# A change to a kernel

A Trainium2 kernel in Tile for eight cores. Each change is traced through the code before it is run; then its result is given, and at the end why.

## The inputs

From the reference program:

~~~python
kernel_name = 'mk_audio_tower_d1_tok_audfeat512_r4_853c15'
~~~

The reference program's inputs, by name, type and shape, before any split over the cores:

~~~text
x: bfloat16 [8, 64, 1000]
L0_tok_W1: bfloat16 [202, 808]
L0_tok_b1: bfloat16 [808]
L0_tok_W2: bfloat16 [808, 128]
L0_tok_b2: bfloat16 [128]
L0_attn_A: bfloat16 [32, 32]
L0_attn_B: bfloat16 [32, 128]
L0_attn_C: bfloat16 [128, 32]
L0_attn_D: bfloat16 [128]
L0_attn_log_dt: bfloat16 [128]
L0_attn_W_out: bfloat16 [128, 128]
L0_attn_b_out: bfloat16 [128]
L0_ffn_Wuz: bfloat16 [256, 128]
L0_ffn_buz: bfloat16 [256]
L0_ffn_Wwz: bfloat16 [256, 256]
L0_ffn_bwz: bfloat16 [256]
L0_ffn_Wur: bfloat16 [256, 128]
L0_ffn_bur: bfloat16 [256]
L0_ffn_Wwr: bfloat16 [256, 256]
L0_ffn_bwr: bfloat16 [256]
L0_ffn_Wu: bfloat16 [256, 128]
L0_ffn_bu: bfloat16 [256]
L0_ffn_Ww: bfloat16 [256, 256]
L0_ffn_bw: bfloat16 [256]
L0_ffn_Wo: bfloat16 [128, 256]
L0_ffn_bo: bfloat16 [128]
~~~

## The kernel

This version passes the check below. Parts that the changes do not touch are left out, as marked.

~~~python
import numpy as np
import ml_dtypes
import concourse.bass as bass
import concourse.tile as tile
from concourse import mybir
from concourse.masks import make_identity
DT = mybir.dt
AF = mybir.ActivationFunctionType
OP = mybir.AluOpType
# ... lines 10 to 16 stand in the diff
    out = []
    for _ in range(n):
        out.append(2 / (1 + a))
        r = (1 - a) / (1 + a)
        a = 1 - r * r
    return out
def input_shard_spec():
    return {"x": (("core_a", "core_b", "hbm"), None, None)}
def _dft_table():
    n = np.arange(200)[:, None].astype(np.float64)
    k = np.arange(101)[None, :].astype(np.float64)
    ph = 2 * np.pi * ((n * k) % 200) / 200
# ... lines 29 to 39 left out
def kernel(tc, ins, outs):
    nc = tc.nc
    from contextlib import ExitStack
    with ExitStack() as es:
        sb = es.enter_context(tc.sbuf_pool(name="sb", bufs=1))
        def T(shape, dt, name):
            return sb.tile(shape, dt, name=name)
        mm = nc.tensor.matmul
        V, A_, G = nc.vector, nc.scalar, nc.gpsimd
        table = nc.inline_tensor(_dft_table(), name="dfttab")
        tab = T([128, 808], BF, "tab")
        x_sb = T([128, 3, 256], BF, "x_sb")
        xr = ins["x"][:, :, :].flatten().rearrange("(t p) -> t p", p=200)
        ld = T([128, 128], BF, "ld")
        a_bf = T([32, 32], BF, "a_bf")
        b_bf = T([32, 128], BF, "b_bf")
# ... lines 56 to 58 left out
        w1b = T([101, 808], BF, "w1b")
        w2 = T([101, 8, 128], BF, "w2")
        b2bc = T([128, 128], BF, "b2bc")
        bobc = T([128, 128], BF, "bobc")
# ... lines 63 to 68 left out
        ab16, an16 = T([102, L], F16, "ab16"), T([101, L], F16, "an16")
        ones = T([128, 128], BF, "ones")
        nhalf = T([128, 1], F32, "nhalf")
        tiny = T([128, 1], F32, "tiny")
        G.memset(nhalf[:], -0.5)
        G.memset(tiny[:], 1e-30)
        idt, id16, id32 = T([128, 128], BF, "idt"), T([128, 128], F16, "id16"), T([32, 32], F32, "id32")
        idb = idt[:]
# ... lines 77 to 112 left out
        U = pk.tile([128, 512], F32, name="U")
        X = pk.tile([128, 512], F32, name="X")
        pro = ExitStack()
        pp = pro.enter_context(tc.psum_pool(name="pp", bufs=1))
        pR, pP, pRE, pIM, pH0, pH1 = [pp.tile([128, 512], F32, name="q" + n) for n in ("R", "P", "RE", "IM", "H0", "H1")]
        PB, gates = {}, []
        def swap():
            pro.close()
            ps = es.enter_context(tc.psum_pool(name="ps", bufs=1))
            for k in "rcz":
                b = ps.tile([128, 2, 512], F32, name="g" + k)
                gates.append(b)
                PB[k] = (b[:, 0, :], b[:, 1, :])
        plan = []
        def op(eng, dur, fn, r, w, pr, rel=0.0):
            plan.append((eng, dur, fn, tuple(r.split()), tuple(w.split()), pr, rel))
        e, dts, mh = T([128, 128], F32, "e"), T([128, 1], F32, "dts"), T([128, 1], F32, "mh")
# ... lines 130 to 141 stand in the diff
        V.memset(BbT[:], 0.0)
        def vop(dur, fn, r, w, pr=0, rel=0.0):
            op("DVE", dur, fn, r, w, pr, rel)
        def pop(dur, fn, r, w, pr=0, rel=0.0):
            op("PE", dur, fn, r, w, pr, rel)
        def aop(dur, fn, r, w, pr=0, rel=0.0):
# ... lines 148 to 156 stand in the diff
        aop(0.08, lambda: A_.activation(Msq[:], M[:], AF.Square, accum_out=ss[:]), "M", "ss")
        aop(0.06, lambda: A_.activation(ss[:], ss[:], AF.Ln), "ss tbl", "ss")
        aop(0.06, lambda: A_.activation(Dr[:], ss[:], AF.Exp, scale=-0.5), "ss tbl", "Dr")
        vop(0.07, lambda: V.tensor_scalar(mh[:], dts[:], 1.0 / 128, None, op0=OP.mult), "dts", "mh", 3)
        vop(0.085, lambda: V.tensor_scalar(I2[:], id32[:], 2.0, None, op0=OP.mult), "id32", "I2", 3)
        for k in range(1, NDBL + 1):
            gop(0.1, lambda k=k: G.tensor_scalar(cI[:, k, :], id32[:], float(1 - mu[k]), None, op0=OP.mult), "id32", f"cI{k}", 3, 10.6)
        vop(0.146, lambda: V.tensor_scalar(Mq[:], M[:], Dr[:, 0:1], None, op0=OP.mult), "M Dr", "Mq")
        vop(0.1, lambda: V.transpose(MqT[:], Mq[:]), "Mq", "MqT")
        pop(0.107, lambda: mm(qR, MqT[:], MqT[:], start=True, stop=True), "MqT", "qR")
        vop(0.1, lambda: V.scalar_tensor_tensor(Rm[0][:], qR, -mu[0] / 32, id32[:], op0=OP.mult, op1=OP.add), "qR id32", "R0")
        vop(0.1, lambda: V.tensor_tensor(Pm[0][:], Rm[0][:], id32[:], op=OP.add), "R0 id32", "P0")
        def upd(k):
# ... lines 170 to 181 left out
        P = Pm[NDBL % 2]
        pn = f"P{NDBL % 2}"
        pB = pR[:, 64:96]
        pop(0.107, lambda: mm(qR, Mq[:], P[:], start=True, stop=True), "Mq " + pn, "qR")
        pop(0.107, lambda: mm(qP, P[:], Mq[:], start=True, stop=True), "Mq " + pn, "qP")
        vop(0.098, lambda: V.tensor_scalar(Xm[:], qR, gain, None, op0=OP.mult), "qR", "Xm")
        vop(0.098, lambda: V.tensor_scalar(XT[:], qP, gain, None, op0=OP.mult), "qP", "XT")
# ... lines 189 to 198 stand in the diff
        g16 = T([101, 8, L], F16, "g16")
        h = T([128, 3, 128], F32, "h")
# ... lines 201 to 207 stand in the diff
            st = T([128, 6], F32, "st" + nm)
            ag = T([128, 2], F32, "ag" + nm)
            rs = T([128, 1], F32, "rs" + nm)
            ve = T([128, 1], F32, "ve" + nm)
            sl = slice(p0, p0 + n)
            ops = [
                lambda: V.bn_stats(st[sl, :], src),
                lambda: V.bn_aggr(ag[sl, :], st[sl, :]),
                lambda: V.tensor_scalar(ve[sl, :], ag[sl, 1:2], 1e-5, None, op0=OP.add),
                lambda: G.tensor_tensor(rs[sl, :], ve[sl, :], nhalf[sl, :], op=OP.pow),
# ... lines 218 to 233 stand in the diff
                return f[nm, self.q][:]
            def N(self, names):
                if self.q:
                    names = names.replace("pRE", "pH0").replace("pIM", "pH1")
                return " ".join(x if x in ("pRE", "pIM", "pH0", "pH1", "X", "tbl") else f"{x}.{self.q}" for x in names.split())
# ... lines 239 to 259 stand in the diff
                go("DVE", 0.065 + self.n / 960, lambda: V.tensor_tensor(F("s"), F("re2"), F("im2"), op=OP.add), "re2 im2", "s")
                go("ACT", d, lambda: A_.activation(F("xa"), RE, AF.Abs), "pRE", "xa")
            def root(self):
                F, go = self.F, self.go
                d, dv = 0.095 + self.n / 1200, 0.065 + self.n / 960
                go("ACT", d, lambda: A_.activation(F("ls"), F("s"), AF.Ln, bias=tiny[:101, 0:1]), "s tbl", "ls")
                go("ACT", d - 0.045, lambda: A_.activation(F("r"), F("ls"), AF.Exp, scale=0.5), "ls tbl", "r")
                go("DVE", dv, lambda: V.tensor_tensor(F("den"), F("r"), F("xa"), op=OP.add), "r xa", "den")
                go("ACT", d - 0.045, lambda: A_.activation(F("ls"), F("den"), AF.Ln), "den tbl", "ls")
# ... lines 269 to 359 stand in the diff
        WDT, WCT = T([128, 128], F16, "WDT"), T([128, 128], F16, "WCT")
        V.memset(WCT[:], 0.0)
        d32 = T([128, 1], F32, "d32")
        def wprep(k, rel):
            for ih in range(2):
                for oh in range(2):
                    op("PE", 0.107, lambda ih=ih, oh=oh: nc.tensor.transpose(xb[:, ih * 256 + oh * 128:ih * 256 + oh * 128 + 128], wn[k][:, oh, ih * 128:(ih + 1) * 128], idb), "", "X", 3, rel)
            for ih in range(2):
                op("ACT", 0.264, lambda ih=ih: A_.activation(W[k][:, ih, :], xb[:, ih * 256:(ih + 1) * 256], AF.Copy), "X", f"W{k}{ih}", 3)
        def uprep(rel):
            for i, k in enumerate("rzc"):
                for oh in range(2):
                    op("PE", 0.107, lambda i=i, k=k, oh=oh: nc.tensor.transpose(xb[:, i * 256 + oh * 128:i * 256 + oh * 128 + 128], un[k][:, oh, :], idb), "", "X", 3, rel)
            for i in range(3):
                op("ACT", 0.264, lambda i=i: A_.activation(UW[:, i, :], xb[:, i * 256:(i + 1) * 256], AF.Copy), "X", f"UW{i}", 3)
        def oprep(rel):
            for kh in range(2):
                op("PE", 0.107, lambda kh=kh: nc.tensor.transpose(xb[:, kh * 128:kh * 128 + 128], won[:, kh * 128:(kh + 1) * 128], idb), "", "X", 3, rel)
            op("PE", 0.107, lambda: nc.tensor.transpose(xb[:, 256:384], wout[:], idb), "", "X", 3, rel)
            op("ACT", 0.158, lambda: A_.activation(wtT[:], xb[:, 256:384], AF.Copy), "X", "wtT", 3)
            op("ACT", 0.264, lambda: A_.activation(WoT[:].rearrange("p a b -> p (a b)"), xb[:, 0:256], AF.Copy), "X", "WoT", 3)
            op("POOL", 0.124, lambda: G.tensor_copy(d32[:], d_bf[:]), "", "d32", 3, rel)
# ... lines 382 to 415 stand in the diff
            lw, rd = {}, {}
            for i, (eng, dur, fn, r, w, pr, rel) in enumerate(plan):
                for x in r:
                    if x in lw:
                        deps[i].add((lw[x], 1))
                for x in w:
# ... lines 422 to 432 left out
            end, free, order = {}, dict.fromkeys(lat, 0.0), []
            todo, last = list(range(n)), False
            while todo:
                cand = []
                for i in todo:
                    if all(d in end for d, _ in deps[i]):
                        eng, dur, fn, r, w, pr, rel = plan[i]
                        t = max([rel, free[eng]] + [end[d] + (0.0 if plan[d][0] == eng and (eng == "PE" or not raw) else lat[plan[d][0]] + (0.1 if pr else 0.0)) for d, raw in deps[i]])
                        cand.append((t, pr, i))
                t0, p0, i0 = min(cand)
# ... lines 443 to 447 left out
                eng, dur = plan[i][0], plan[i][1]
# ... lines 449 to 457 left out
        S = T([128, 384], F16, "S")
# ... lines 459 to 469 left out
        om, cv = four("om"), four("cv")
# ... lines 471 to 475 left out
        h1 = T([128, 3, 128], F32, "h1")
        x2 = [T([128, 128], F16, f"x2_{i}") for i in range(2)]
        for t in x2:
            zero(t[:], 0.135)
        x2T = [T([128, 64], F16, f"x2T_{i}") for i in range(2)]
# ... lines 481 to 489 left out
        def ssm_act(k):
            if k < L:
                A_.activation(S[:, k:k + 1], U[:, k:k + 1], AF.Tanh)
        def bulk(ci, which):
            t0, t1 = CHUNKS[ci]
            for i, k in enumerate("rzc"):
                if k not in which:
                    continue
                for m in range(2):
                    bk = PB[k][m]
                    st = (k, m) not in started
# ... lines 501 to 555 stand in the diff
                A_.activation(hs16[:, :, t0:t1], hist[:, t0 + 1:t1 + 1, :].rearrange("p t (m i) -> p m t i", i=2)[:, :, :, 1], AF.Copy)
            def om_a():
                for kh in range(2):
                    mm(X[:, 128:256], hs16[:, kh, j * 128:(j + 1) * 128], WoT[:, kh, :], start=(kh == 0), stop=False)
            def om_b():
                mm(X[:, 128:256], ones[:], boP[:], start=False, stop=True)
            def sg():
# ... lines 563 to 598 stand in the diff
                if t > 0:
                    for kh in range(2):
                        for m in range(2):
                            wmm(PB["r"], t, WS, kh, m, c16[b][:, kh:kh + 1])
                    ssm_act(cur)
                    cur += 1
# ... lines 605 to 625 left out
                run(t, "pe0")
                ssm_mm(cur)
                if t > 0:
                    for m in range(2):
                        for kh in range(2):
# ... lines 631 to 637 stand in the diff
                run(t, "pe")
                if t < L - 1:
                    run(t, "dve")
                    V.tensor_scalar(WS[:, 0, 0:192], W["r"][:, 0, 0:192], om[a][:, 0, 1:2], None, op0=OP.mult)
                    V.tensor_scalar(WS[:, 1, :], W["r"][:, 1, :], om[a][:, 1, 1:2], None, op0=OP.mult)
                    for kh in range(2):
                        for m in range(2):
                            wmm(PB["r"], t + 1, W["r"], kh, m, vp[a][:, kh, 0:1])
                    wmm(PB["z"], t + 1, W["z"], 0, 0, vp[a][:, 0, 0:1])
                else:
# ... lines 648 to 659 stand in the diff
            cc.remote_dma_broadcast_einops(every[:], mine[:].rearrange("p a b -> p (a b)"), remote_sem=recv, repeat="R p f -> S p R f")
            cc.wait_inc(recv, 16, acquire=[every[:]])
        out = outs[0]
        ev = every[:].rearrange("p r (j d) -> p r j d", j=3)
        for j in range(2):
            (nc.sync if j else nc.scalar).dma_start(out=out[:, j * 128:(j + 1) * 128, :].rearrange("r p d -> p r d"), in_=ev[:, :, j, :])
        nc.sync.dma_start(out=out[:, 256:320, :].rearrange("r p d -> p r d"), in_=ev[:64, :, 2, :])
~~~

## The check

Each version is built for the chip and then run in the instruction-level simulator with its race detector on. The run must end, and the outputs must be finite and agree with the reference within bounds. A version can fail by a data race, a semaphore race, a deadlock, NaN or inf, wrong values, a read of memory that it has not written, or a refusal by the build. The simulator fills memory that was never written with NaN and refuses most reads of bytes that still belong to an earlier tile. Tile gives a tile its slot at its first write; tiles of one tag take their slots in the order in which the code first writes them, while other ready work may be reordered; a deadlock over slots is found when the kernel is built.

## Change 1, to the kernel above

~~~diff
--- before.py
+++ after.py
@@ -10,7 +10,8 @@
 ET = mybir.EngineType
 F32, F16, BF = DT.float32, DT.float16, DT.bfloat16
 L = 320
-CHUNKS = [(0, 8), (8, 16), (16, 24), (24, 40), (40, 72), (72, 128), (128, 192), (192, 256), (256, 320)]
+CHUNKS = [(0, 8), (8, 12), (12, 18), (18, 28), (28, 48), (48, 88), (88, 128), (128, 192), (192, 256), (256, 320)]
+PARTS = [(0, 64), (64, 128), (128, 256), (256, 320)]
 NDBL = 11
 PI = float(np.pi)
 def _mu(n, a=3e-6):
@@ -130,12 +131,13 @@
         ldc, ah, cI = T([128, 128], F32, "ldc"), T([32, 32], F32, "ah"), T([32, NDBL + 1, 32], F32, "cI")
         mu = _mu(NDBL + 1)
         gain = float(np.prod(mu)) / 32
-        M, Msq, Mq, MqT, Xm, XT, Zm, invT = [T([32, 32], F32, n) for n in ("M", "Msq", "Mq", "MqT", "Xm", "XT", "Zm", "invT")]
+        M, Msq, Mq, MqT, Xm, XT, Zm = [T([32, 32], F32, n) for n in ("M", "Msq", "Mq", "MqT", "Xm", "XT", "Zm")]
         ss, Dr = T([32, 1], F32, "ss"), T([32, 1], F32, "Dr")
         Rm = [T([32, 32], F32, f"Rm{i}") for i in range(3)]
         Pm = [T([32, 32], F32, f"Pm{i}") for i in range(2)]
         AbT, BbT = T([128, 128], F16, "AbT"), T([128, 128], F16, "BbT")
-        b32 = T([32, 128], F32, "b32")
+        bs16, bsT, iT16, v16, Dr2 = T([32, 128], F16, "bs16"), T([128, 32], F16, "bsT"), T([32, 128], F16, "iT16"), T([32, 64], F16, "v16"), T([32, 1], F32, "Dr2")
+        V.memset(iT16[:], 0.0)
         qR, qP = pR[:32, 0:32], pP[:32, 0:32]
         AX = mybir.AxisListType.X
         V.memset(AbT[:], 0.0)
@@ -148,9 +150,8 @@
             op("ACT", dur, fn, r, w, pr, rel)
         def gop(dur, fn, r, w, pr=0, rel=0.0):
             op("POOL", dur, fn, r, w, pr, rel)
-        gop(0.23, lambda: G.tensor_copy(b32[:], b_bf[:]), "", "b32", 3, 16.0)
         aop(0.1, lambda: A_.preload_act_table_set("natural_log_exp_and_others"), "", "tbl", 0, 8.8)
-        vop(0.1, lambda: V.tensor_scalar(ldc[:], ld[:], float(np.log(1e-4)), 0.0, op0=OP.max, op1=OP.min), "", "ldc", 0, 11.9)
+        vop(0.1, lambda: V.tensor_scalar(ldc[:], ld[:], float(np.log(1e-4)), 0.0, op0=OP.max, op1=OP.min), "", "ldc", 0, 12.1)
         aop(0.2, lambda: A_.activation(e[:], ldc[:], AF.Exp, accum_out=dts[:]), "ldc tbl", "dts")
         vop(0.1, lambda: V.tensor_scalar(ah[:], a_bf[:], -0.5 / 128, None, op0=OP.mult), "", "ah", 0, 12.3)
         vop(0.163, lambda: V.scalar_tensor_tensor(M[:], ah[:], dts[:32, 0:1], id32[:], op0=OP.mult, op1=OP.add), "ah dts id32", "M")
@@ -189,10 +190,15 @@
         pop(0.107, lambda: mm(qR, MqT[:], Xm[:], start=True, stop=True), "MqT Xm", "qR")
         vop(0.102, lambda: V.tensor_tensor(Zm[:], I2[:], qR, op=OP.subtract), "I2 qR", "Zm")
         pop(0.107, lambda: mm(qP, Zm[:], XT[:], start=True, stop=True), "Zm XT", "qP")
-        vop(0.158, lambda: V.tensor_scalar(invT[:], qP, Dr[:, 0:1], None, op0=OP.mult), "qP Dr", "invT")
-        pop(0.107, lambda: mm(pB, b32[:], invT[:], start=True, stop=True), "b32 invT", "qR")
-        vop(0.102, lambda: V.scalar_tensor_tensor(AbT[:32, 0:32], invT[:], 2.0, id32[:], op0=OP.mult, op1=OP.subtract), "invT id32", "AbT")
-        vop(0.158, lambda: V.tensor_scalar(BbT[:, 0:32], pB, mh[:, 0:1], None, op0=OP.mult), "qR mh", "BbT")
+        vop(0.098, lambda: V.tensor_copy(iT16[:, 0:32], qP), "qP", "iT")
+        vop(0.158, lambda: V.scalar_tensor_tensor(AbT[:32, 0:32], qP, Dr2[:, 0:1], id32[:], op0=OP.mult, op1=OP.subtract), "qP Dr2 id32", "AbT")
+        vop(0.07, lambda: V.tensor_scalar(Dr2[:], Dr[:], 2.0, None, op0=OP.mult), "Dr", "Dr2", 3)
+        gop(0.5, lambda: G.tensor_scalar(bs16[:], b_bf[:], Dr[:, 0:1], mh[:32, 0:1], op0=OP.mult, op1=OP.mult), "Dr mh", "bs", 2, 16.0)
+        bx = X[:, 0:16].bitcast(F16)
+        pop(0.107, lambda: nc.tensor.transpose(bx, bs16[:], id16[:32, :32]), "bs", "X", 2)
+        aop(0.08, lambda: A_.activation(bsT[:], bx, AF.Copy), "X", "bsT", 2)
+        pop(0.107, lambda: mm(pR[:, 64:96], bs16[:], iT16[:, 0:32], start=True, stop=True), "bs iT", "qR", 3)
+        vop(0.1, lambda: V.tensor_copy(BbT[:, 0:32], pR[:, 64:96]), "qR", "BbT", 3)
         xT = T([128, 2, 384], BF, "xT")
         xb = X[:, :].bitcast(BF)
         ub = U[:, :].bitcast(BF)
@@ -201,7 +207,6 @@
         hb2 = T([128, 3, 128], F32, "hb2")
         x1 = T([128, 3, 128], F16, "x1")
         x1T = T([128, 384], F16, "x1T")
-        nj = (128, 128, 64)
         def layernorm(dst, src, nm, eng=None):
             n = src.shape[0]
             p0 = src.base_partition() if callable(src.base_partition) else src.base_partition
@@ -218,16 +223,16 @@
                 lambda: (eng or V).tensor_scalar(dst, src, ag[sl, 0:1], rs[sl, 0:1], op0=OP.subtract, op1=OP.mult),
             ]
             return ops
-        slices = ((0, 128, (0,)), (128, L, (1, 2)))
+        slices = ((0, 64), (64, L))
         f = {}
-        for q, (a, b, js) in enumerate(slices):
+        for q, (a, b) in enumerate(slices):
             for n in ("re2", "im2", "xa", "sx", "sy", "s", "r", "den", "rec", "ls", "w", "at", "iq", "m", "q0"):
                 f[n, q] = T([101, b - a], F32, f"{n}_{q}")
         class Tok:
             def __init__(self, q):
                 self.q = q
-                self.a, self.b, self.js = slices[q]
-                self.pr = 1
+                self.a, self.b = slices[q]
+                self.pr = (1, 2)[q]
                 self.n = self.b - self.a
                 self.RE, self.IM = ((pRE, pIM), (pH0, pH1))[q][0][:101, 0:self.n], ((pRE, pIM), (pH0, pH1))[q][1][:101, 0:self.n]
             def F(self, nm):
@@ -239,21 +244,22 @@
             def go(self, kind, dur, fn, r, w, rel=0.0, pr=None):
                 op(kind, dur, fn, self.N(r), self.N(w), self.pr if pr is None else max(pr, 0), rel)
             def front(self):
-                q, a, b, js, F, RE, IM, go = self.q, self.a, self.b, self.js, self.F, self.RE, self.IM, self.go
-                o, n, g, bk, bn = (0, 128, 128, xb, "X") if q == 0 else (0, 192, 96, ub, "U")
+                q, a, b, F, RE, IM, go = self.q, self.a, self.b, self.F, self.RE, self.IM, self.go
+                n = self.n
+                bk, bn, js = ((xb, "X", ((0, 0, 128),)), (ub, "U", ((0, 0, 128), (1, 128, 96), (2, 224, 96))))[q]
                 def tr():
-                    for i, j in enumerate(js):
+                    for j, o, g in js:
                         for kh in range(2):
-                            nc.tensor.transpose(bk[:, o + kh * n + i * g:o + kh * n + i * g + g], x_sb[:g, j, kh * 128:kh * 128 + 128], idb[:g, :g])
+                            nc.tensor.transpose(bk[:, kh * 320 + o:kh * 320 + o + g], x_sb[:g, j, kh * 128:kh * 128 + 128], idb[:g, :g])
                 def dftmm(dst, i, c):
                     kh, j = c // 2, c % 2
                     mm(dst, dft[:, kh, j, i, :], xT[:, kh, a:b], start=(c == 0), stop=(c == 3))
-                op("PE", 0.214 * len(js), tr, "", bn, 0, (11.4, 11.9)[q])
-                op("ACT", 0.05 + n * 2 / 1200, lambda: A_.activation(xT[:, :, a:a + n], bk[:, o:o + 2 * n].rearrange("p (k c) -> p k c", k=2), AF.Copy), bn, f"xT.{q}", 0)
+                op("PE", 0.214 * len(js), tr, "", bn, 0, (11.4, 12.1)[q])
+                op("ACT", 0.05 + n * 2 / 1200, lambda: A_.activation(xT[:, :, a:a + n], bk[:, 0:640].rearrange("p (k c) -> p k c", k=2)[:, :, a:b], AF.Copy), bn, f"xT.{q}", 0)
                 for c in range(4):
-                    go("PE", self.n / 1200, lambda c=c: dftmm(RE, 0, c), "xT", "pRE", 12.0, pr=-1)
+                    go("PE", self.n / 1200, lambda c=c: dftmm(RE, 0, c), "xT", "pRE", 12.0, pr=0)
                 for c in range(4):
-                    go("PE", self.n / 1200, lambda c=c: dftmm(IM, 1, c), "xT", "pIM", pr=-1)
+                    go("PE", self.n / 1200, lambda c=c: dftmm(IM, 1, c), "xT", "pIM", pr=0)
                 d = 0.05 + self.n / 1200
                 go("ACT", d, lambda: A_.activation(F("re2"), RE, AF.Square), "pRE", "re2")
                 go("ACT", d, lambda: A_.activation(F("im2"), IM, AF.Square), "pIM", "im2")
@@ -269,91 +275,77 @@
                 go("ACT", d - 0.045, lambda: A_.activation(F("rec"), F("ls"), AF.Exp, scale=-1.0), "ls tbl", "rec")
             def mid(self):
                 q, a, b, F, RE, IM, go = self.q, self.a, self.b, self.F, self.RE, self.IM, self.go
-                d, dv, dp = 0.145 + self.n / 1200, 0.065 + self.n / 960, (0.41, 0.546)[q]
-                go("ACT", d, lambda: A_.activation(F("sx"), RE, AF.Sign, bias=tiny[:101, 0:1]), "pRE", "sx", pr=2)
-                go("DVE", dv, lambda: V.tensor_tensor(F("iq"), IM, F("sx"), op=OP.mult), "pIM sx", "iq", pr=2)
+                d, dv, dp = 0.145 + self.n / 1200, 0.065 + self.n / 960, (0.23, 0.71)[q]
+                go("ACT", d, lambda: A_.activation(F("sx"), RE, AF.Sign, bias=tiny[:101, 0:1]), "pRE", "sx", pr=1 + 2 * q)
+                go("DVE", dv, lambda: V.tensor_tensor(F("iq"), IM, F("sx"), op=OP.mult), "pIM sx", "iq", pr=1 + 2 * q)
                 go("DVE", dv, lambda: V.tensor_tensor(F("w"), F("iq"), F("rec"), op=OP.mult), "iq rec", "w")
-                go("ACT", d, lambda: A_.activation(F("sy"), IM, AF.Sign, bias=tiny[:101, 0:1]), "pIM", "sy", pr=2)
-                go("POOL", dp, lambda: G.tensor_tensor(F("m"), F("sy"), F("sx"), op=OP.mult), "sx sy", "m", pr=2)
-                go("POOL", dp, lambda: G.tensor_tensor(F("q0"), F("sy"), F("m"), op=OP.subtract), "sy m", "q0", pr=2)
-                go("ACT", d - 0.05, lambda: A_.activation(ab16[0:101, a:b], F("r"), AF.Copy, scale=1.0 / 32), "r", "ab16", pr=1 + q)
+                go("ACT", d, lambda: A_.activation(F("sy"), IM, AF.Sign, bias=tiny[:101, 0:1]), "pIM", "sy", pr=1 + 2 * q)
+                go("POOL", dp, lambda: G.tensor_tensor(F("m"), F("sy"), F("sx"), op=OP.mult), "sx sy", "m", pr=1 + 2 * q)
+                go("POOL", dp, lambda: G.tensor_tensor(F("q0"), F("sy"), F("m"), op=OP.subtract), "sy m", "q0", pr=1 + 2 * q)
+                go("ACT", d - 0.05, lambda: A_.activation(ab16[0:101, a:b], F("r"), AF.Copy, scale=1.0 / 32), "r", "ab16", pr=1 + 2 * q)
             def arc(self):
                 a, b, F, go = self.a, self.b, self.F, self.go
                 d, dv = 0.095 + self.n / 1200, 0.065 + self.n / 960
-                go("ACT", d, lambda: A_.activation(F("at"), F("w"), AF.Arctan), "w tbl", "at", pr=1 + self.q)
-                go("DVE", dv, lambda: V.scalar_tensor_tensor(an16[:, a:b], F("q0"), PI / 4, F("at"), op0=OP.mult, op1=OP.add), "q0 at", "an16", pr=1 + self.q)
+                go("ACT", d, lambda: A_.activation(F("at"), F("w"), AF.Arctan), "w tbl", "at", pr=3 * self.q)
+                go("DVE", dv, lambda: V.scalar_tensor_tensor(an16[:, a:b], F("q0"), PI / 4, F("at"), op0=OP.mult, op1=OP.add), "q0 at", "an16", pr=3 * self.q)
             def w1(self):
                 a, b = self.a, self.b
                 for m in range(8):
                     bi = m % 4
-                    bn = ("pRE", "pIM", "pH0", "pH1")[bi]
-                    pm = (pRE, pIM, pH0, pH1)[bi][:101, 0:b - a]
+                    bn = ("pRE", "pIM", "U", "X")[bi]
+                    pm = (pRE, pIM, U, X)[bi][:101, 0:b - a]
                     er = T([101, b - a], F32, f"er{m}")
-                    op("PE", self.n * 2 / 1200, lambda m=m, pm=pm: w1mm(m, 0, pm), f"ab16.0 an16.0 w1b", bn, 1)
-                    op("ACT", 0.05 + self.n / 1200, lambda pm=pm, er=er: w1erf(er, pm), bn + " tbl", f"er{m}", 1)
-                    op("DVE", 0.065 + self.n / 960, lambda m=m, pm=pm, er=er: w1g(m, 0, er, pm), f"er{m} {bn}", f"g{m}", 1)
-        def w1mm(m, q, pm, parts=(0, 1)):
-            a, b = slices[q][:2]
+                    op("PE", self.n * 2 / 1200, lambda m=m, pm=pm: w1mm(m, a, b, pm), "ab16.0 an16.0 w1b", bn, 1)
+                    op("ACT", 0.05 + self.n / 1200, lambda pm=pm, er=er: w1erf(er[:], pm), bn + " tbl", f"er{m}", 1)
+                    op("DVE", 0.065 + self.n / 960, lambda m=m, pm=pm, er=er: w1g(m, a, b, er[:], pm), f"er{m} {bn}", f"g{m}", 1)
+        def w1mm(m, a, b, pm, parts=(0, 1)):
             if 0 in parts:
                 mm(pm, w1a[:, m * 101:(m + 1) * 101], ab16[:, a:b], start=True, stop=False)
             if 1 in parts:
                 mm(pm, w1b[:, m * 101:(m + 1) * 101], an16[:, a:b], start=False, stop=True)
         def w1erf(er, pm):
-            A_.activation(er[:], pm, AF.Erf, scale=float(32 / np.sqrt(2)))
-        def w1g(m, q, er, pm):
-            a, b = slices[q][:2]
-            V.scalar_tensor_tensor(g16[:, m, a:b], er[:], 1.0, pm, op0=OP.add, op1=OP.mult)
-        erl = [T([101, 192], F32, f"erl{i}") for i in range(2)]
-        def w1_loop(m0, m1):
-            its = [[] for _ in range(2 * (m1 - m0) + 2)]
-            for m in range(m0, m1):
-                pm = X[:101, 256 * (m % 2):256 * (m % 2) + 192]
-                i = 2 * (m - m0)
-                its[i].append(("pe", lambda m=m, pm=pm: w1mm(m, 1, pm, (0,))))
-                its[i + 1].append(("pe", lambda m=m, pm=pm: w1mm(m, 1, pm, (1,))))
-                its[i + 2].append(("act1", lambda m=m, pm=pm: w1erf(erl[m % 2], pm)))
-                its[i + 3].append(("dve0", lambda m=m, pm=pm: w1g(m, 1, erl[m % 2], pm)))
-            return its
-        def w2_loop(j):
-            n = nj[j]
-            ph = X[:n, 0:128]
-            tb = X[:, 256:320].bitcast(F16)
-            ln = layernorm(x1[:n, j, :], h[:n, j, :], f"a{j}", G)
-            cols = slice(j * 128, j * 128 + n)
-            def w2mm(m):
-                mm(ph, g16[:, m, cols], w2[:, m, :], start=(m == 0), stop=(m == 7))
-            return [
-                [("pe", lambda: (w2mm(0), w2mm(1)))],
-                [("pe", lambda: (w2mm(2), w2mm(3)))],
-                [("pe0", lambda: (w2mm(4), w2mm(5))), ("pe", lambda: (w2mm(6), w2mm(7)))],
-                [("dve0", lambda: V.scalar_tensor_tensor(h[:n, j, :], ph, 16.0, b2bc[:n, :], op0=OP.mult, op1=OP.add))],
-                [("dve0", ln[0]), ("dve", ln[1]), ("pool", lambda: G.tensor_tensor(hb2[:n, j, :], h[:n, j, :], bobc[:n, :], op=OP.add))],
-                [("dve0", ln[2]), ("pool", ln[3])],
-                [("pool", ln[4])],
-                [("pe", lambda: nc.tensor.transpose(tb[:, 0:n], x1[:n, j, :], id16[:n, :n]))],
-                [("act1", lambda: A_.activation(x1T[:, cols], tb[:, 0:n], AF.Copy)), ("pe", lambda: (uB(j * 128, j * 128 + n), hb_mm(j)))],
-                [("dve0", lambda: hb_add(j))],
-            ]
-        def w2ln(j):
-            n = nj[j]
-            q = min(j, 1)
-            pr = (1, 4, 4)[j]
-            ph = (pH0, pH1, pRE)[j][:n, 384:512]
-            bn = ("pH0", "pH1", "pRE")[j]
-            tb = (U, X, X)[j][:, 448:512].bitcast(F16)
-            tn = "UXX"[j]
+            A_.activation(er, pm, AF.Erf, scale=float(32 / np.sqrt(2)))
+        def w1g(m, a, b, er, pm):
+            V.scalar_tensor_tensor(g16[:, m, a:b], er, 1.0, pm, op0=OP.add, op1=OP.mult)
+        class Part:
+            def __init__(self, i):
+                self.a, self.b = PARTS[i]
+                self.j = self.a // 128
+                self.o = self.j * 128
+                self.p0, self.p1 = self.a - self.o, self.b - self.o
+                self.sl = slice(self.p0, self.p1)
+                self.ln = layernorm(x1[self.sl, self.j, :], h[self.sl, self.j, :], f"a{i}")
+            def w2mm(self, ph, m):
+                mm(ph[:self.p1, :], g16[:, m, self.o:self.b], w2[:, m, :], start=(m == 0), stop=(m == 7))
+            def hop(self, ph):
+                V.scalar_tensor_tensor(h[self.sl, self.j, :], ph[self.sl, :], 16.0, b2bc[self.sl, :], op0=OP.mult, op1=OP.add)
+            def hbop(self):
+                G.tensor_tensor(hb2[self.sl, self.j, :], h[self.sl, self.j, :], bobc[self.sl, :], op=OP.add)
+            def tr(self, tb):
+                mm(tb, x1[:self.p1, self.j, :], id16[:self.p1, self.sl], start=True, stop=True)
+            def cp(self, tb):
+                A_.activation(x1T[:, self.a:self.b], tb, AF.Copy)
+            def uB(self):
+                mm(U[:, self.a:self.b], BbT[:], x1T[:, self.a:self.b], start=False, stop=True, skip_group_check=True)
+            def hb_mm(self, ps=X):
+                mm(ps[:self.p1, 384:512], x1T[:, self.o:self.b], WDT[:], start=True, stop=True)
+            def hb_add(self, ps=X):
+                V.tensor_tensor(hb2[self.sl, self.j, :], ps[self.sl, 384:512], hb2[self.sl, self.j, :], op=OP.add)
+        parts = [Part(i) for i in range(4)]
+        def w2ln():
+            p = parts[0]
+            ph, tb = pRE[:, 384:512], U[:, 448:512]
             for m in range(8):
-                op("PE", 0.107, lambda m=m: mm(ph, g16[:, m, j * 128:j * 128 + n], w2[:, m, :], start=(m == 0), stop=(m == 7)), f"g{m}.{q} {bn}", bn, pr, 18.0)
-            ln = layernorm(x1[:n, j, :], h[:n, j, :], f"a{j}")
-            op("DVE", 0.202, lambda: V.scalar_tensor_tensor(h[:n, j, :], ph, 16.0, b2bc[:n, :], op0=OP.mult, op1=OP.add), bn, f"h{j}", pr)
-            op("DVE", 0.202, ln[0], f"h{j}", f"st{j}", pr)
-            op("POOL", 0.383, lambda: G.tensor_tensor(hb2[:n, j, :], h[:n, j, :], bobc[:n, :], op=OP.add), f"h{j}", f"hb{j}", pr + 1)
-            op("DVE", 0.075, ln[1], f"st{j}", f"ag{j}", pr)
-            op("DVE", 0.069, ln[2], f"ag{j}", f"ve{j}", pr)
-            op("POOL", 0.505, ln[3], f"ve{j}", f"rs{j}", pr)
-            op("DVE", 0.256, ln[4], f"rs{j} ag{j} h{j}", f"x1{j}", pr)
-            op("PE", 0.107, lambda: nc.tensor.transpose(tb[:, 0:n], x1[:n, j, :], id16[:n, :n]), f"x1{j} id16", tn, pr)
-            op("ACT", 0.158, lambda: A_.activation(x1T[:, j * 128:j * 128 + n], tb[:, 0:n], AF.Copy), tn, f"xt{j}", pr)
+                op("PE", 0.107, lambda m=m: p.w2mm(ph, m), f"g{m} pRE", "pRE", 1, 17.0)
+            op("DVE", 0.202, lambda: p.hop(ph), "pRE", "h0", 1)
+            op("DVE", 0.202, p.ln[0], "h0", "st0", 1)
+            op("POOL", 0.383, p.hbop, "h0", "hb0", 2)
+            op("DVE", 0.075, p.ln[1], "st0", "ag0", 1)
+            op("DVE", 0.069, p.ln[2], "ag0", "ve0", 1)
+            op("POOL", 0.505, p.ln[3], "ve0", "rs0", 1)
+            op("DVE", 0.256, p.ln[4], "rs0 ag0 h0", "x10", 1)
+            op("PE", 0.107, lambda: p.tr(tb), "x10 id16", "U", 1)
+            op("ACT", 0.105, lambda: p.cp(tb), "U", "xt0", 1)
         W = {k: T([128, 2, 256], BF, "W" + k) for k in "rzc"}
         UW = T([128, 3, 256], BF, "UW")
         WoT, wtT = T([128, 2, 128], BF, "WoT"), T([128, 128], BF, "wtT")
@@ -382,34 +374,32 @@
             op("PE", 0.107, lambda: mm(X[:32, 256:384], c_bf[:], wtT[:], start=True, stop=True), "wtT", "X", 3)
             op("POOL", 0.574, lambda: G.tensor_scalar(WDT[:], wtT[:], d32[:, 0:1], None, op0=OP.mult), "wtT d32", "WDT", 3)
             op("DVE", 0.198, lambda: V.tensor_copy(WCT[:32, :], X[:32, 256:384]), "X", "WCT", 3)
-        def hb_mm(j):
-            n = nj[j]
-            mm(X[:n, 384:512], x1T[:, j * 128:j * 128 + n], WDT[:], start=True, stop=True)
-        def hb_add(j):
-            n = nj[j]
-            V.tensor_tensor(hb2[:n, j, :], X[:n, 384:512], hb2[:n, j, :], op=OP.add)
-        uB = lambda a, b: mm(U[:, a:b], BbT[:], x1T[:, a:b], start=(a == 0), stop=True, skip_group_check=True)
         t0, t1 = Tok(0), Tok(1)
+        table_set = lambda name: aop(1.283, lambda: A_.preload_act_table_set(name), "", "tbl", 0)
         t0.front()
         t1.front()
         t0.root()
-        t1.root()
-        aop(1.283, lambda: A_.preload_act_table_set("sigmoid_and_others"), "", "tbl", 1)
+        table_set("sigmoid_and_others")
         vop(0.279, lambda: V.tensor_scalar(w1b[:], w1b[:], 1.0 / 16, None, op0=OP.mult), "", "w1b", 1, 13.8)
         t0.mid()
-        t1.mid()
         t0.arc()
         t0.w1()
+        table_set("natural_log_exp_and_others")
+        t1.root()
+        table_set("sigmoid_and_others")
+        t1.mid()
+        oprep(20.0)
+        uprep(20.0)
+        wprep("z", 20.0)
+        wprep("c", 20.0)
         wprep("r", 20.0)
-        wprep("z", 21.0)
-        wprep("c", 22.2)
-        oprep(24.5)
-        uprep(23.5)
-        w2ln(0)
+        w2ln()
         t1.arc()
-        pop(0.107, lambda: uB(0, 128), "BbT xt0", "U")
-        pop(0.107, lambda: hb_mm(0), "xt0 WDT", "X", 3)
-        vop(0.202, lambda: hb_add(0), "X hb0", "hb0", 3)
+        pop(0.053, lambda: mm(pIM[:32, 0:64], bsT[:], x1T[:, 0:64], start=True, stop=True), "bsT xt0", "pIM", 1)
+        vop(0.13, lambda: V.tensor_copy(v16[:], pIM[:32, 0:64]), "pIM", "v16", 1)
+        pop(0.053, lambda: mm(U[:, 0:64], iT16[:], v16[:], start=True, stop=True), "iT v16", "U", 0)
+        pop(0.107, lambda: parts[0].hb_mm(pRE), "xt0 WDT", "pRE", 3)
+        vop(0.202, lambda: parts[0].hb_add(pRE), "pRE hb0", "hb0", 3)
         def emit_plan():
             n = len(plan)
             deps = [set() for _ in range(n)]
@@ -501,55 +491,152 @@
                     started.add((k, m))
                     mm(bk[:, t0:t1], UW[:, i, m * 128:(m + 1) * 128], x2T[ci % 2][:, 0:t1 - t0], start=st, stop=False, skip_group_check=True)
                     mm(bk[:, t0:t1], biasL[:, i, m * 128:(m + 1) * 128], ones[:, 0:t1 - t0], start=False, stop=True, skip_group_check=True)
-        def post(ci):
-            t0, t1 = CHUNKS[ci]
-            j = t0 // 128
-            off = t0 - j * 128
-            p1 = t1 - j * 128
-            hh = h1[:p1, j, :]
-            xx = x2[ci % 2]
-            ln = layernorm(xx[:p1, :], hh, f"b{ci}", V if ci < 2 else G)
-            def a_mm():
-                mm(X[:, 0:128], S[:, j * 128:(j + 1) * 128], WCT[:], start=True, stop=True)
-            def a_add():
-                V.tensor_tensor(hh, X[:p1, 0:128], hb2[:p1, j, :], op=OP.add)
-            def tr():
-                mm(X[:, 256:256 + t1 - t0], xx[:], id16[:, off:off + t1 - t0], start=True, stop=True)
-            def cp():
-                A_.activation(x2T[ci % 2][:, 0:t1 - t0], X[:, 256:256 + t1 - t0], AF.Copy)
-            b = lambda which: (lambda: bulk(ci, which))
-            if ci == 0:
-                pop(0.107, a_mm, "S WCT", "X")
-                vop(0.202, a_add, "X hb0", "h1")
-                vop(0.202, ln[0], "h1", "lnst")
-                vop(0.075, ln[1], "lnst", "lnag")
-                vop(0.07, ln[2], "lnag", "lnve")
-                gop(0.505, ln[3], "lnve", "lnrs")
-                vop(0.256, ln[4], "lnrs lnag h1", "lnx")
-                pop(0.053, tr, "lnx", "X")
-                aop(0.057, cp, "X", "x2T0")
-                pop(0.12, lambda: (swap(), bulk(0, "z")), "x2T0 UW0 UW1 UW2", "pH0 pH1")
-                pop(0.12, lambda: bulk(0, "c"), "x2T0 UW0 UW1 UW2", "pRE pIM")
-                pop(0.12, lambda: bulk(0, "r"), "x2T0 UW0 UW1 UW2", "qR qP")
-                return None
-            if ci == 1:
-                return [
-                    [("pe", a_mm)],
-                    [("dve0", a_add), ("dve", ln[0])],
-                    [("dve0", ln[1]), ("dve0", ln[2]), ("pool", ln[3])],
-                    [("dve0", ln[4]), ("pe0", tr), ("act", cp), ("pe", b("rcz"))],
-                ]
-            return [
-                [("pe", a_mm)],
-                [("dve0", a_add)],
-                [("dve0", ln[0]), ("dve", ln[1])],
-                [("dve0", ln[2]), ("pool", ln[3])],
-                [("pool", ln[4])],
-                [("pe", tr)],
-                [("act1", cp), ("pe", b("r"))],
-                [("pe0", b("c")), ("pe", b("z"))],
-            ]
-        def outp(t0, t1):
+        class Chunk:
+            def __init__(self, ci):
+                self.ci = ci
+                self.t0, self.t1 = CHUNKS[ci]
+                self.j = self.t0 // 128
+                self.o = self.j * 128
+                p1 = self.p1 = self.t1 - self.o
+                self.hh = h1[:p1, self.j, :]
+                self.xx = x2[ci % 2]
+                self.ln = layernorm(self.xx[:p1, :], self.hh, f"b{ci}")
+                self.ps = X[:, 256:256 + self.t1 - self.t0]
+            def a_mm(self):
+                mm(X[:, 0:128], S[:, self.o:self.o + 128], WCT[:], start=True, stop=True)
+            def a_add(self):
+                V.tensor_tensor(self.hh, X[:self.p1, 0:128], hb2[:self.p1, self.j, :], op=OP.add)
+            def tr(self):
+                mm(self.ps, self.xx[:], id16[:, self.t0 - self.o:self.t1 - self.o], start=True, stop=True)
+            def cp(self):
+                A_.activation(x2T[self.ci % 2][:, 0:self.t1 - self.t0], self.ps, AF.Copy)
+        def post0():
+            c = Chunk(0)
+            pop(0.107, c.a_mm, "S WCT", "X")
+            vop(0.202, c.a_add, "X hb0", "h1")
+            vop(0.202, c.ln[0], "h1", "lnst")
+            vop(0.075, c.ln[1], "lnst", "lnag")
+            vop(0.07, c.ln[2], "lnag", "lnve")
+            gop(0.505, c.ln[3], "lnve", "lnrs")
+            vop(0.256, c.ln[4], "lnrs lnag h1", "lnx")
+            pop(0.053, c.tr, "lnx", "X")
+            aop(0.057, c.cp, "X", "x2T0")
+            for i, (k, bn) in enumerate((("z", "pH0 pH1"), ("c", "pRE pIM"), ("r", "qR qP"))):
+                pop(0.12, lambda i=i, k=k: (i == 0 and swap(), bulk(0, k)), "x2T0 UW0 UW1 UW2", bn)
+        class Filler:
+            STEP = 1169
+            WIN = {
+                "act1": ("ACT", -513, -190, 0),
+                "dve0": ("DVE", -277, 10, 1),
+                "pool": ("POOL", 576, 1440, 2),
+                "pe0": ("PE", -172, 140, 3),
+                "pe": ("PE", 328, 550, 4),
+                "dve": ("DVE", 72, 278, 5),
+            }
+            LAT = {("PE", "ACT"): 200, ("PE", "DVE"): 200, ("ACT", "PE"): 226, ("ACT", "DVE"): 204, ("DVE", "PE"): 218, ("DVE", "DVE"): 135,
+                   ("DVE", "POOL"): 230, ("POOL", "DVE"): 230, ("POOL", "PE"): 250, ("DVE", "ACT"): 220, ("POOL", "POOL"): 60, ("ACT", "POOL"): 230}
+            def __init__(self):
+                self.cur, self.items, self.locks = {}, {}, []
+            def fit(self, slots, dur, est, after):
+                for t in range(max(1, int(est // self.STEP) - 1), 2 * L):
+                    for s in slots:
+                        eng, w0, w1, o = self.WIN[s]
+                        if (t, o) < after:
+                            continue
+                        st = max(t * self.STEP + w0, self.cur.get((t, s), 0), est)
+                        if st + dur <= t * self.STEP + w1:
+                            return st, t, s
+                raise AssertionError
+            def task(self, ops, est=0, after=(0, 0)):
+                done, i, first = [], 0, est
+                trial, lock = [], None
+                e0, pe, pa = est, None, after
+                while i < len(ops):
+                    slots, dur, fn, lk = ops[i]
+                    est = e0 if pe is None else e0 + self.LAT.get((pe, self.WIN[slots[0]][0]), 60)
+                    if "a" in lk:
+                        mark = (i, e0, pe, pa, est)
+                        floor = est
+                    if "a" in lk or lock is None:
+                        base = est
+                    st, t, s = self.fit(slots, dur, base if "a" in lk else est, pa)
+                    if "a" in lk:
+                        lock = st
+                    trial.append((i, st, t, s, dur, fn))
+                    self.cur_save = self.cur.get((t, s))
+                    hist_cur = ((t, s), self.cur.get((t, s)))
+                    self.cur[(t, s)] = st + dur
+                    trial[-1] += (hist_cur,)
+                    e0, pe, pa = st + dur, self.WIN[s][0], (t, self.WIN[s][3])
+                    if "r" in lk:
+                        bad = [b for a, b in self.locks if lock < b and a < e0]
+                        if bad:
+                            while trial and trial[-1][0] >= mark[0]:
+                                (key, old) = trial.pop()[6]
+                                if old is None:
+                                    self.cur.pop(key)
+                                else:
+                                    self.cur[key] = old
+                            i, e0, pe, pa, _ = mark
+                            ops = list(ops)
+                            e0 = max(bad) - (0 if pe is None else self.LAT.get((pe, self.WIN[ops[i][0][0]][0]), 60)) + 1
+                            lock = None
+                            continue
+                        self.locks.append((lock, e0))
+                        lock = None
+                    i += 1
+                out = []
+                for (_, st, t, s, dur, fn, _) in trial:
+                    self.items.setdefault((t, s), []).append((st, fn))
+                    out.append((st + dur, self.WIN[s][0], (t, self.WIN[s][3])))
+                return out
+            def run(self, t, slot):
+                for _, fn in sorted(self.items.pop((t, slot), []), key=lambda x: x[0]):
+                    fn()
+        fl = Filler()
+        run = fl.run
+        PEs, DVs = ("pe0", "pe"), ("dve0", "dve")
+        ready = {0: None}
+        def plan_part(w1cols, ps):
+            a, b = w1cols
+            big = b - a > 128
+            end = (0, (0, 0))
+            er = [T([101, b - a], F32, f"erl{a}{i}") for i in range(2)]
+            pm = X[:101, 0:b - a]
+            gend = []
+            for m in range(8):
+                mms = [(PEs, 160, lambda m=m: w1mm(m, a, b, pm, (0,)), "a"), (PEs, 160, lambda m=m: w1mm(m, a, b, pm, (1,)), "")] if big else [(PEs, 107, lambda m=m: w1mm(m, a, b, pm), "a")]
+                o = fl.task(mms + [(("act1",), 50 + (b - a) * 5 // 6, lambda m=m: w1erf(er[m % 2][:], pm), ""), (("dve0",) if big else DVs, 66 + (b - a) * 17 // 16, lambda m=m: w1g(m, a, b, er[m % 2][:], pm), "r")])
+                gend.append(o[-1])
+            g_end, g_after = max(x[0] for x in gend), max(x[2] for x in gend)
+            for i in ps:
+                p = parts[i]
+                ph, tb = X[:, 0:128], X[:, 256:256 + p.b - p.a]
+                o = fl.task([(PEs, 214, lambda p=p, ph=ph, m=m: (p.w2mm(ph, m), p.w2mm(ph, m + 1)), "a" if m == 0 else "") for m in (0, 2, 4, 6)]
+                            + [(DVs, 202, lambda p=p, ph=ph: p.hop(ph), "r")], g_end + 218, g_after)
+                e, _, af = o[-1]
+                fl.task([(("pool",), 383, p.hbop, "")], e + 230, af)
+                o = fl.task([(DVs, 202, p.ln[0], ""), (DVs, 75, p.ln[1], ""), (DVs, 69, p.ln[2], ""), (("pool",), 505, p.ln[3], ""), (("dve0",), 256, p.ln[4], ""),
+                             (PEs, 107, lambda p=p, tb=tb: p.tr(tb), "a"), (("act1",), 50 + (p.b - p.a) * 5 // 6, lambda p=p, tb=tb: p.cp(tb), "r"), (PEs, 107, p.uB, "")], e + 135, af)
+                print("uB", p.a, "needed", (p.a - 8) // 2, "placed", o[-1][2])
+                x = fl.task([(PEs, 107, p.hb_mm, "a"), (DVs, 202, p.hb_add, "r")], o[-2][0] + 226, o[-2][2])
+                ready[i] = x[-1]
+        def plan_chunk(ci):
+            c = Chunk(ci)
+            n = c.t1 - c.t0
+            st = (c.t1 - nssm + 1) // 2
+            est, af = st * fl.STEP + 200, (st, 2)
+            part = max(i for i, (a, b) in enumerate(PARTS) if a < c.t1)
+            add_est, add_af = (ready[part][0] + 135, ready[part][2]) if ready[part] else (0, (0, 0))
+            o = fl.task([(("pe",), 107, c.a_mm, "a"), (DVs, 202, c.a_add, "r")], max(est, add_est), max(af, add_af))
+            e, _, af = o[-1]
+            o = fl.task([(DVs, 202, c.ln[0], ""), (DVs, 75, c.ln[1], ""), (DVs, 69, c.ln[2], ""), (("pool",), 505, c.ln[3], ""), (DVs, 200, c.ln[4], ""),
+                         (PEs, 53, c.tr, "a"), (("act1",), 50 + n * 5 // 6, c.cp, "r")], e + 135, af)
+            e, _, af = o[-1]
+            d = 4 * max(27, n * 5 // 6)
+            bs = [fl.task([(sl, d, lambda k=k: bulk(ci, k), "")], e + 226, af)[0][2] for k, sl in (("r", ("pe",)), ("c", ("pe0",)), ("z", ("pe",)))]
+            print("chunk", c.t0, "deadline", c.t0 - 1, "placed", max(bs))
+        def plan_out(t0, t1):
             j = t0 // 128
             sl = slice(t0 - j * 128, t1 - j * 128)
             def cv():
@@ -563,36 +650,31 @@
                 A_.activation(o32[sl, :], X[sl, 128:256], AF.Sigmoid)
             def ad():
                 G.tensor_tensor(mine[sl, j, :], o32[sl, :], h1[sl, j, :], op=OP.add)
-            return [[("act1", cv), ("pe", om_a)], [("pe0", om_b)], [("act1", sg), ("pool", ad)]]
-        sched = {}
-        def place(start, items):
-            for i, it in enumerate(items):
-                for slot, f in it:
-                    sched.setdefault((start + i, slot), []).append(f)
-        def run(t, slot):
-            for f in sched.get((t, slot), []):
-                f()
+            if t1 == L:
+                return [cv, om_a, om_b, sg, ad]
+            fl.task([(("act1",), 200, cv, ""), (("pe",), 214, om_a, "a"), (PEs, 107, om_b, ""), (("act1",), 158, sg, "r"), (("pool",), 410, ad, "")],
+                    (t1 + 1) * fl.STEP - 513, (t1 + 1, 0))
         nssm = CHUNKS[0][1]
         for k in range(nssm):
             if k:
                 pop(0.027, lambda k=k: ssm_mm(k), "S AbT U", "U")
-            aop(0.052, lambda k=k: ssm_act(k), "U", "S")
-        post(0)
+            aop(0.052, lambda k=k: ssm_act(k), "U tbl", "S")
+        post0()
         with tc.manual_schedule(engines={ET.PE, ET.Activation, ET.DVE, ET.Pool}):
             emit_plan()
             RR, CC, ZZ = gates
             cur = nssm
-            ci = 1
-            tnow = 0
-            for ci in range(1, len(CHUNKS)):
-                done = (CHUNKS[ci][1] - nssm + 1) // 2
-                place(done, post(ci))
-            place(24, w1_loop(0, 3))
-            place(40, w1_loop(3, 8))
-            place(50, w2_loop(1))
-            place(68, w2_loop(2))
+            plan_chunk(1)
+            plan_chunk(2)
+            plan_chunk(3)
+            plan_chunk(4)
+            plan_part((64, 128), (1,))
+            plan_chunk(5)
+            plan_part((128, 320), (2, 3))
+            for ci in range(6, len(CHUNKS)):
+                plan_chunk(ci)
             for t0 in range(0, 256, 64):
-                place(t0 + 80, outp(t0, t0 + 64))
+                plan_out(t0, t0 + 64)
             for t in range(L):
                 a, b = t % 2, 1 - t % 2
                 RP = slice(408 + 2 * a, 410 + 2 * a)
@@ -631,7 +713,6 @@
                             wmm(PB["c"], t, W["c"], kh, m, rh[a][:, kh:kh + 1])
                 if t < L - 1:
                     A_.activation(WS[:, 0, 192:256], W["r"][:, 0, 192:256], AF.Copy, scale=om[a][:, 0, 1:2])
-                run(t, "act")
                 for m in range(2):
                     A_.activation(c16[a][:, m:m + 1], PB["c"][m][:, t:t + 1], AF.Tanh)
                 A_.activation(cv[a][:, :, 0], CC[:, :, t], AF.Tanh)
@@ -648,12 +729,8 @@
                     run(t, "dve")
             a = (L - 1) % 2
             V.tensor_tensor_scan(hist[:, L, :], flat(om[a]), flat(cv[a]), 0.0, op0=OP.mult, op1=OP.add)
-            for t in range(L, L + 8):
-                for s in ("act1", "pe", "pe0", "pool"):
-                    run(t, s)
-            for it in outp(256, 320):
-                for slot, f in it:
-                    f()
+            for fn in plan_out(256, 320):
+                fn()
         every = T([128, 8, 384], BF, "every")
         with tc.collective(replica_groups=[list(range(8))], shared_outs=[every[:]], sems=1) as cc:
             (recv,) = cc.sems
~~~

### Trace

1. The diff, hunk by hunk.
- Constants: `CHUNKS` goes from 9 to 10 entries, and `PARTS` is new.
- Tiles: `invT` and `b32` go; `bs16`, `bsT`, `iT16`, `v16` and `Dr2` are new, with a memset of `iT16`.
- The `b32` copy goes, and the release of `ldc` moves to 12.1.
- Tail of the inverse: `AbT` now comes from `qP` and `Dr2`; `iT16`, `bs16`, `bsT` and `BbT` are formed anew, using X columns 0:16 and `pR[:, 64:96]`.
- `nj` goes.
- `Tok` slices become 0:64 and 64:320, with new transposes into X and U and new priorities.
- `w1` of token 0 now uses banks pRE, pIM, U and X.
- `Part` and `plan_part` replace `w1_loop` and `w2_loop`; `w2ln` covers only part 0.
- Plan order changes: two more table switches, then `v16` and U columns 0:64.
- `Chunk`, `post0` and `Filler` replace `post` and `place`; the `act` slot and the tail loop go.

2. CHUNKS. The starts and ends meet: 0, 8, 12, 18, 28, 48, 88, 128, 192, 256, 320. No chunk crosses 128 or 256, so `j = t0 // 128` holds. The largest is 64 wide, and `x2T` is `[128, 64]`. The constant fits.

3. New tiles and who writes them. `iT16` is zeroed whole, then `iT16[:, 0:32]` gets `qP`. `bs16` is `[32, 128]`, from `b_bf` scaled by `Dr[:, 0:1]` and `mh[:32, 0:1]`, two fp32 pointer scalars of one dtype, on Pool with SBUF operands only. `bsT` is written by the ACT copy of `bx`, which is `X[:, 0:16].bitcast(F16)`, 32 half-words per partition: 32 columns, an even unit-step run. `v16` is written from `pIM[:32, 0:64]`. `Dr2` is written by `V.tensor_scalar(Dr2[:], Dr[:], 2.0, ...)`, and by nothing else shown.

4. Does each writer come before its reader? The code appends to `plan` in the order of the calls, so the list here is: `iT16` copy, then `AbT` with reads `"qP Dr2 id32"`, then the `Dr2` op with reads `"Dr"` and writes `"Dr2"`. The reader is listed before the writer, unlike every other pair in this hunk.
The question is whether `emit_plan` mends that. It walks `enumerate(plan)` and does `for x in r: if x in lw: deps[i].add((lw[x], 1))`. When it reaches the `AbT` op, `lw` holds `qP` but no `Dr2`, because no earlier op wrote that name. So `AbT` gets no edge from the `Dr2` op.
When the walk reaches the `Dr2` op, `lw, rd = {}, {}` shows that readers are recorded too, and the branch `for x in w:` follows. Its body is left out. If it adds the usual write-after-read edge from recorded readers, the `Dr2` op must follow the `AbT` op on every schedule.

5. What if that left-out body adds no such edge? Then order rests on time: `Dr2` would be ready right after `Dr`, far earlier than `qP`, and would be emitted first, at priority 3 in a free DVE gap. In that case the kernel would be right by timing alone. The existence of `rd` and the pair `(d, raw)` unpacked in `for d, raw in deps[i]`, with a test `not raw`, show that edges of a second kind, not read-after-write, exist. With them the order is reader first. That is the strong reading of the printed lines.

6. Does Tile itself restore the order? Emission runs under `tc.manual_schedule(engines={PE, Activation, DVE, Pool})`, and both ops are DVE. The dependencies are tracked from the order of the calls, so a read traced before the write becomes a write that must wait for the read. `Dr2[:, 0:1]` is a tile that no instruction has written when `V.scalar_tensor_tensor(AbT[:32, 0:32], qP, Dr2[:, 0:1], ...)` is issued. Nothing above writes it: the memsets cover `iT16`, `AbT` and `BbT` only. So the scalar is read from bytes never written, and a slot is only given at the later write. Finding: an uninitialised read of `Dr2`.

7. What would follow in values. If the read were let through, the memory holds NaN, so `AbT[:32, 0:32]` is NaN, and `ssm_mm` carries it into U and S from step 1 on. The refusal of the read or the NaN comes at the same instruction.

8. Algebra of the rest. Before: `invT = Dr*qP`, and U is `invT^T b x` times `mh`. Now `v16` is `(b*Dr*mh) x`, and U is `iT16^T v16`, the same product. `BbT` is `bs16^T iT16`, also the same; rows of U above 32 are zero through the zeroed `iT16`. These close, given that `mh` agrees across partitions, which the left-out load of `ld` decides.

9. U and its bits. `mm(U[:, 0:64], iT16[:], v16[:], start=True, ...)` clears the bank's bits and sets those of columns 0:64. The Trainium skill's PSUM page says a matmul without the first flag overwrites where the bit is clear, so `Part.uB` with `start=False` on columns 64:128, 128:256 and 256:320 overwrites old residue from the transposes. The part 0 transpose at columns 448:512 is read by `cp` before it, through `xt0`. This closes.

10. Token transposes. For q=1, `bk` columns `kh * 320 + o` with o of 0, 128 and 224 and widths 128, 96 and 96 reach 640 bf16 columns, within 1024. The copy takes `[:, :, 64:320]`. Token 0's copy takes columns 0:64 of X, of which 0:128 of each `kh` were written. Widths of 256 fit pH0 and pH1.

11. Parts. Part 1 (64:128) multiplies `g16[:, m, 0:128]`, so token 0's 0:64 and the filler's 64:128 are both present. `tr` contracts `x1[:128, 0, :]`, rows 0:64 from part 0. Part 3 has `p1` = 64 with `sl` 0:64. Start partitions are 0 or 64. These close.

12. Filler timing. Part 1's `uB` must land by t = 28; eight `w1` tasks at about one step each, plus about two for `w2` and a few for the norm, give somewhere near 20, with lock contention added. Placement is printed, not asserted, so this stays a smaller risk. Dropping the `act` slot leaves no task naming it. Items past t = 319 would be lost with the tail loop, but `plan_out` starts at 257 at the latest.

13. Weighing. The `Dr2` order is met first, during the prologue, and is certain if the omitted dependency branch orders writers after readers, which `rd` indicates. Deadlines of the filler rank below. The forecast is a read of memory never written; a NaN report or a build refusal of the same read are the neighbouring outcomes.

Verdict before the run: it reads memory that it has not written, or goes out of bounds (chance of passing: 13 in 100).

### Result

The version read memory that it had not written, or went out of bounds.

~~~text
concourse.bass_interp.WorkerFailure: Worker process crashed during simulation: 1 (exit code 1), 2 (exit code 1), 3 (exit code 1), 4 (exit code 1), 5 (exit code 1), 6 (exit code 1), 7 (exit code 1), 8 (exit code 1)
Worker 1 raised RuntimeError: Attempt to read data for sbuf tensor Dr2_216 (id: 63) accessed memory that's uninitialized
(The other workers' errors are in this exception's `raised`, and on stderr.)
~~~

## Trying a fix

Step 4 of the trace found the order and step 6 the read: the tensor `Dr2_216` of the message is the tile `Dr2`, read as `Dr2[:, 0:1]` by the `AbT` op, which is queued before the op that writes `Dr2`. The repair must queue the writer first.

~~~diff
--- before.py
+++ after.py
@@ -192,6 +192,6 @@
         pop(0.107, lambda: mm(qP, Zm[:], XT[:], start=True, stop=True), "Zm XT", "qP")
         vop(0.098, lambda: V.tensor_copy(iT16[:, 0:32], qP), "qP", "iT")
+        vop(0.07, lambda: V.tensor_scalar(Dr2[:], Dr[:], 2.0, None, op0=OP.mult), "Dr", "Dr2", 3)
         vop(0.158, lambda: V.scalar_tensor_tensor(AbT[:32, 0:32], qP, Dr2[:, 0:1], id32[:], op0=OP.mult, op1=OP.subtract), "qP Dr2 id32", "AbT")
-        vop(0.07, lambda: V.tensor_scalar(Dr2[:], Dr[:], 2.0, None, op0=OP.mult), "Dr", "Dr2", 3)
         gop(0.5, lambda: G.tensor_scalar(bs16[:], b_bf[:], Dr[:, 0:1], mh[:32, 0:1], op0=OP.mult, op1=OP.mult), "Dr mh", "bs", 2, 16.0)
         bx = X[:, 0:16].bitcast(F16)
~~~

With the writer first, `lw` holds `Dr2` when the `AbT` op is walked, so that op gains a read-after-write edge and the scalar is defined. No tile or operation is added. The other new names are queued writer before reader. What remains is what the crash may have hidden: a filler placement that misses its step, such as `uB` for columns 64:128, or a left-out line that no longer fits. The order itself is sure, so passing is more likely than not. Chance of passing: 77 in 100.

The patched version gave wrong values.

~~~text
AssertionError: relative error 2.380750e-01 > 2e-2
assert 0.23807499018920106 < 0.02
~~~

### A second try, on top of the first

The first fault is gone; wrong values that it hid now show. The message gives only an error of 0.238 over 0.02. `Filler.task` checks locks on X by time, but code order decides the data. In `WIN`, `dve` runs 72 to 278 and `pe` 328 to 550, yet `run(t, "pe")` is emitted before `run(t, "dve")`. Recounted for `plan_part((64, 128), (1,))`: chunk 1 fills `dve0` of step 4, so `w1g(1)` takes `dve` of step 4, 4748 to 4882. The next `w1mm(2)` starts at 5004 in `pe` of step 4. It is emitted first and overwrites `X[:101, 0:64]` before `w1g(1)` reads it, spoiling `g16`. The repair must make code order agree with planned time. Swapping the adjacent calls and their orders mends every such pair; widening the locks would delay chunk 2.

~~~diff
--- before.py
+++ after.py
@@ -531,6 +531,6 @@
                 "pool": ("POOL", 576, 1440, 2),
                 "pe0": ("PE", -172, 140, 3),
-                "pe": ("PE", 328, 550, 4),
-                "dve": ("DVE", 72, 278, 5),
+                "pe": ("PE", 328, 550, 5),
+                "dve": ("DVE", 72, 278, 4),
             }
             LAT = {("PE", "ACT"): 200, ("PE", "DVE"): 200, ("ACT", "PE"): 226, ("ACT", "DVE"): 204, ("DVE", "PE"): 218, ("DVE", "DVE"): 135,
@@ -717,7 +717,8 @@
                     A_.activation(c16[a][:, m:m + 1], PB["c"][m][:, t:t + 1], AF.Tanh)
                 A_.activation(cv[a][:, :, 0], CC[:, :, t], AF.Tanh)
+                if t < L - 1:
+                    run(t, "dve")
                 run(t, "pe")
                 if t < L - 1:
-                    run(t, "dve")
                     V.tensor_scalar(WS[:, 0, 0:192], W["r"][:, 0, 0:192], om[a][:, 0, 1:2], None, op0=OP.mult)
                     V.tensor_scalar(WS[:, 1, :], W["r"][:, 1, :], om[a][:, 1, 1:2], None, op0=OP.mult)
~~~

`w1g(1)` is now emitted before `w1mm(2)`, and so for any `dve` and `pe` pair of one step. No task can need `pe` before `dve` in one step, since 328 lies past 278. Each engine keeps its own order of fixed work. The placement of part 1's `uB` recounts to step 27, against 28 needed. The risk left is a missed deadline in part 2, needed at 60, or another value fault. Chance of passing: 72 in 100.

The patched version passed the check.

The run confirms both patches together; neither the swap of the `run` calls nor the new orders in `WIN` was tested alone, and the patched version was not run on a chip. It cures both faults and gives up no part of the change. "mends every such pair" is too wide: step 319 still runs `pe` first, as its `dve` call stands in the `else` branch. Part 2's deadline was not recounted; `STEP`, `LAT` and `WIN` remain hand-set estimates.

## Why change 1 failed

Two rules decide the case. First, `emit_plan` takes dependencies from the list order of `plan`, not from names alone: a reader appended ahead of its writer finds nothing in `lw`. Before the change `AbT` read `invT`, whose writer was appended first.

Second, a lock laid out in planned time protects a bank region only if the code emits the work that uses the region in that same order. Accesses to one tile that conflict are ordered as the code writes them, whatever time a planner gave them. Before the change `place` put each piece at a fixed step, and `w1_loop` alternated two halves of X by `m % 2`, so the next product did not land on the one still to be read. `plan_part` uses one region for all eight.

A chip would be harmed too (not run there). For `AbT`, reader and writer are both on the Vector engine, whose queue the Trainium skill (PSUM page) calls strict FIFO, so the scalar is right only if an earlier run left the same values there. The inverted `pe` and `dve` work is fixed in the program's order, so a chip would compute the same wrong `g16`.

The trace in hindsight. The forecast was right for the first fault, and by the true cause. Step 4 decided it, and step 6 carried it to the unwritten read.

False in part is step 6, "the memsets cover `iT16`, `AbT` and `BbT` only": the printed memsets also cover `nhalf`, `tiny` and `WCT`. None covers `Dr2`, so the finding stands.

Steps 4 and 5 rested on the left-out body of `for x in w:`. Step 7 leaned on the left-out `ssm_mm`, and its NaN is not run. The result settles step 5's doubt: time did not put the writer first.

The trace missed the second fault. Step 11 checked the columns and rows of the parts, and step 12 looked at deadlines, the dropped `act` slot and the lost tail loop. Neither compared the windows in `WIN` with the order of the `run` calls. "Near 20" in step 12 is a guess; the placements that the code prints are not shown. The patched version passed, so no miss of a deadline spoiled its values beyond the bound.

To carry over. Where a kernel builds its own instruction list and takes dependencies from list order, check for each new named operand that the writer is appended before its first reader. Where it also plans work by estimated time, check that slots whose work touches the same bytes are emitted in the order of their time windows: a lock that holds in time does not hold in the program if two such slots are emitted the other way round.
